# A change to a kernel

A Trainium2 kernel in Tile. Each change is traced through the code before it is run; then its result is given, and at the end why.

## The inputs

From the reference program:

~~~python
kernel_name = 'mk_gnn_ffn_d4_gnn_r16_cf23c2'
~~~

The reference program's inputs, by name, type and shape:

~~~text
x: float32 [625, 512]
src: int32 [10000]
dst: int32 [10000]
edge_weight: float32 [10000]
L0_gnn_W: float32 [512, 512]
L0_gnn_b: float32 [512]
L0_ffn_ln1_g: float32 [512]
L0_ffn_ln1_b: float32 [512]
L0_ffn_Wq: float32 [512, 512]
L0_ffn_bq: float32 [512]
L0_ffn_Wk: float32 [512, 512]
L0_ffn_bk: float32 [512]
L0_ffn_Wv: float32 [512, 512]
L0_ffn_bv: float32 [512]
L0_ffn_Wo: float32 [512, 512]
L0_ffn_bo: float32 [512]
L0_ffn_gate_W: float32 [512, 8]
L0_ffn_gate_b: float32 [8]
L0_ffn_W1: float32 [8, 512, 2048]
L0_ffn_b1: float32 [8, 2048]
L0_ffn_W2: float32 [8, 2048, 512]
L0_ffn_b2: float32 [8, 512]
L1_gnn_W: float32 [512, 512]
L1_gnn_b: float32 [512]
L1_ffn_ln_g: float32 [512]
L1_ffn_ln_b: float32 [512]
L1_ffn_wg_group: float32 [512, 4]
L1_ffn_wg_inner: float32 [4, 512, 8]
L1_ffn_W1: float32 [4, 8, 512, 128]
L1_ffn_b1: float32 [4, 8, 128]
L1_ffn_W2: float32 [4, 8, 128, 512]
L1_ffn_b2: float32 [4, 8, 512]
L1_ffn_gln_g: float32 [4, 512]
L1_ffn_gln_b: float32 [4, 512]
L2_gnn_gate_W: float32 [512, 4]
L2_gnn_gate_b: float32 [4]
L2_gnn_Wl: float32 [4, 2, 512, 512]
L2_gnn_bl: float32 [4, 2, 512]
L2_gnn_Wr: float32 [4, 2, 512, 512]
L2_ffn_W_ih: float32 [4, 2048, 512]
L2_ffn_W_hh: float32 [4, 2048, 512]
L2_ffn_b_ih: float32 [4, 2048]
L2_ffn_b_hh: float32 [4, 2048]
L2_ffn_W_sel: float32 [4, 1536]
L2_ffn_b_sel: float32 [4]
L3_gnn_W1: float32 [512, 1024]
L3_gnn_b1: float32 [1024]
L3_gnn_W2: float32 [1024, 512]
L3_gnn_b2: float32 [512]
L3_ffn_pos_w: float32 [512, 1, 3]
L3_ffn_pos_b: float32 [512]
L3_ffn_qkv_w: float32 [1536, 512]
L3_ffn_qkv_b: float32 [1536]
L3_ffn_wo_w: float32 [512, 512]
L3_ffn_wo_b: float32 [512]
~~~

## The kernel

This version passes the check below. Parts that the changes do not touch are left out, as marked.

~~~python
from contextlib import ExitStack
import concourse.bass as bass
import concourse.tile as tile
from concourse import mybir
from concourse.bass import ds
from concourse._compat import with_exitstack
F32 = mybir.dt.float32
F16 = mybir.dt.float16
BF16 = mybir.dt.bfloat16
I32 = mybir.dt.int32
U32 = mybir.dt.uint32
U16 = mybir.dt.uint16
# ... lines 13 to 15 left out
ET = mybir.EngineType
PSUM = bass.MemoryType.PSUM
DRAM = bass.MemoryType.DRAM
N, D, P, NT = 625, 512, 125, 5
KC = D // 128
HALVES = ((0, 313), (313, 312))
EDGES = 10000
EC = EDGES // P
CAP = 32
EPS = 1e-5
NEG = -3.0e38
FAR = -1.0e30
HEADS = 8
STEPS = 25
BLOCKS = N // STEPS
SLOTS = 128
# ... lines 32 to 37 stand in the diff
        nc = tc.nc
        pool = lambda name, bufs, **k: stack.enter_context(tc.tile_pool(name=name, bufs=bufs, **k))
        self.keep = pool("keep", 1)
        self.dram = pool("scratch", 1, space=DRAM)
        self.stack = stack
        self.open_mid("right")
        part = self.keep.tile([128, 1], F32, name="part")
        nc.gpsimd.iota(part, pattern=[[0, 1]], base=0, channel_multiplier=1,
                       allow_small_or_imprecise_dtypes=True)
        self.ident = self.keep.tile([128, 128], F32, name="ident")
        nc.vector.tensor_scalar(self.ident, self.iota[:, :128], part, None, op0=ALU.is_equal)
        self.ones = self.keep.tile([128, 128], F32, name="ones")
        nc.vector.memset(self.ones, 1.0)
        self.graph = {
            k: self.dram.tile([P, NT, N], F32, name=f"graph_{k}") for k in ("weighted", "mean", "sym")
        }
    def open_mid(self, side):
        self.outer, self.smalls, self.inner = (self.stack.enter_context(ExitStack()) for _ in range(3))
# ... lines 56 to 63 left out
    def weight(self, src, a, behind=None):
        t = self.weights.tile([128, 2048], F32, name="w")
        v = t.rearrange("p (a b) -> p a b", a=a)
        if behind is not None:
# ... lines 68 to 130 left out
    def feature_major(self, ps, dst, src, copy=None):
# ... lines 132 to 170 left out
    def aggregate_T(self, ps, dst, m, h):
        for f in range(KC):
            for i, (n0, w) in enumerate(HALVES):
                pa = ps.tile([128, 512], F32, name="pa")
# ... lines 175 to 178 left out
    def linear(self, out, xT, t, w, start=True, stop=True):
# ... lines 180 to 183 left out
    def linear_T(self, out, xT, n0, w, wt, c, start=True, stop=True):
# ... lines 185 to 188 left out
    def attention(self, qT, kT, v, wo, scale, topk, finish):
        nc, tc = self.nc, self.tc
        PAIRS = HEADS // 2
        turns = [(t, c) for t in range(NT) for c in range(PAIRS)]
        with ExitStack() as st:
            E = st.enter_context
            work = E(tc.tile_pool(name="att", bufs=2))
# ... lines 196 to 200 left out
            state = {}
# ... lines 202 to 246 left out
            def transposes(i, x):
                if not x:
                    state[i] = state[i], work.tile([P, 2, NT, P], F32, name="pT")
# ... lines 250 to 261 left out
            def pv(i):
                t, c = turns[i]
                _, pT = state.pop(i)
                if c == 0:
                    state["oT"] = work.tile([128, PAIRS, P], F32, name="oT")
# ... lines 267 to 305 left out
def graph_and_L0_gnn(C):
    nc, tc, I = C.nc, C.tc, C.ins
    W0, W1 = 512, N - 512
    with ExitStack() as st:
        E = st.enter_context
        pool = E(tc.tile_pool(name="g", bufs=1))
        T = lambda shape, name, dtype=F32: pool.tile(shape, dtype, name=name)
# ... lines 313 to 345 left out
        def sort(t):
# ... lines 347 to 363 left out
            def weights():
                half = lambda i, h: parts[:, t, i].bitcast(U16)[:, h::2]
# ... lines 366 to 379 left out
        bias = C.row_bcast(pool, I["L0_gnn_b"], D, "bias")
# ... lines 381 to 390 left out
        with ExitStack() as st2:
# ... lines 392 to 395 left out
            for t in range(NT):
# ... lines 397 to 401 left out
                for c in range(CAP):
                    hd = hot_dst(hot, where[:, t, 1, c:c + 1])
                    hs = one_hots(hot, where[:, t, 0, c:c + 1], [parts[:, t, k, c:c + 1] for k in range(3)], P)
                    for k in range(4):
                        i = min(k, 1)
                        first, last = c == 0 and k < 2, c == CAP - 1 and k in (0, 3)
# ... lines 408 to 456 left out
        ps = E(tc.tile_pool(name="g_ps2", bufs=3, space=PSUM))
        drow, inv, trow, srow = (T([P, N], k) for k in ("drow", "inv", "trow", "srow"))
        m, sym, m0 = (T([P, NT, N], k) for k in ("m", "sym", "m0"))
        xT = T([128, KC, N], "xT")
# ... lines 461 to 507 left out
        C.stats = C.small.tile([P, NT, 6], F32, name="ln_st")
# ... lines 509 to 518 left out
        for n0, w_ in HALVES:
# ... lines 520 to 537 left out
def L0_ffn(C):
    nc, tc, I = C.nc, C.tc, C.ins
    E8, FF = 8, 2048
    W = lambda name: I["L0_ffn_" + name]
    C.ahead = C.stack.enter_context(ExitStack())
    ahead = C.ahead.enter_context(tc.tile_pool(name="ahead", bufs=1))
    with ExitStack() as st:
# ... lines 545 to 549 left out
        loaded = {}
# ... lines 551 to 562 left out
        C.layernorm(xn, C.x, st=C.stats)
        t_tok = pool.tile([P, NT, D], F32, name="t_tok")
        with ExitStack() as st2:
            apool = st2.enter_context(tc.tile_pool(name="aa", bufs=1))
# ... lines 567 to 570 left out
                xT = apool.tile([128, KC, N], F32, name="xT")
# ... lines 572 to 614 left out
        with ExitStack() as st2:
            E2 = st2.enter_context
            rpool = E2(tc.tile_pool(name="a_r", bufs=1))
            R = lambda shape, name: rpool.tile(shape, F32, name=name)
# ... lines 619 to 715 left out
            work = E2(tc.tile_pool(name="a_work", bufs=2))
            ps_h = E2(tc.tile_pool(name="a_ps_h", bufs=2, space=PSUM))
            ps_y = E2(tc.tile_pool(name="a_ps_y", bufs=1, space=PSUM))
            ps_o = E2(tc.tile_pool(name="a_ps_o", bufs=1, space=PSUM))
# ... lines 720 to 779 left out
def L0_late(C, pool, tT, sel):
    nc, tc = C.nc, C.tc
    E8 = 8
    W = lambda name: C.ins["L0_ffn_" + name]
    with ExitStack() as st:
# ... lines 785 to 795 left out
                po = ps.tile([P, D], F32, name="po")
# ... lines 797 to 801 left out
        ps_o = E(tc.tile_pool(name="al_ps_o", bufs=1, space=PSUM))
# ... lines 803 to 824 left out
    nc, tc, I = C.nc, C.tc, C.ins
# ... lines 826 to 828 left out
        ps = E(tc.tile_pool(name="b_ps", bufs=2, space=PSUM))
        bias = C.row_bcast(pool, I["L1_gnn_b"], D, "bias")
# ... lines 831 to 833 left out
        xT = pool.tile([128, KC, N], F32, name="xT")
# ... lines 835 to 850 left out
def L1_ffn(C):
    nc, tc, I = C.nc, C.tc, C.ins
    G, EX, NG = 4, 8, 5
    ALL, AT = G * EX, 10
    W = lambda name: I["L1_ffn_" + name]
    with ExitStack() as st:
        E = st.enter_context
        pool = E(tc.tile_pool(name="c", bufs=1))
        R = lambda shape, name: pool.tile(shape, F32, name=name)
        ring = E(tc.tile_pool(name="c_w", bufs=RING))
        parts = [(g, q, n) for g in range(G) for q in range(2) for n in ("W1", "W2")]
        loaded = {}
# ... lines 863 to 880 left out
        C.gate_w = C.small.tile([128, KC, 4], F32, name="gate_w", bufs=1)
# ... lines 882 to 889 left out
        lg = pool.tile([P, NT, NG, EX], F32, name="lg")
        nc.vector.memset(lg, FAR)
        part, offs, beyond = R([128, 1], "part"), R([P, NT, G, 2], "offs"), R([P, 2, NT], "beyond")
        small_iota = dict(allow_small_or_imprecise_dtypes=True)
        nc.gpsimd.iota(part, pattern=[[0, 1]], base=0, channel_multiplier=1, **small_iota)
# ... lines 895 to 903 left out
        before = R([P, P], "before")
# ... lines 905 to 918 left out
        def fetch(e):
            fetched[e] = at_pool.tile([SLOTS, D], F32, name="at_e")
            nc.gpsimd.indirect_dma_start(out=fetched[e], out_offset=None, in_=nodes[:, :],
                                         in_offset=bass.IndirectOffsetOnAxis(ap=who[:, e:e + 1], axis=0))
        with tc.tile_pool(name="c_ps", bufs=2, space=PSUM) as ps, tc.tile_pool(name="c_x", bufs=1) as xpool:
# ... lines 924 to 926 left out
            xT = xpool.tile([128, KC, N], F32, name="xT")
# ... lines 928 to 1012 left out
            late, lj, slot = R([P, 4, NT], "late"), R([P, 2, NT], "lj"), R([P, 4, NT], "slot")
# ... lines 1014 to 1030 left out
        work = E(tc.tile_pool(name="c_work", bufs=3))
        ps_t = E(tc.tile_pool(name="c_ps_t", bufs=2, space=PSUM))
        ps_h = E(tc.tile_pool(name="c_ps_h", bufs=2, space=PSUM))
        ps_y = E(tc.tile_pool(name="c_ps_y", bufs=2, space=PSUM))
        ps_g = E(tc.tile_pool(name="c_ps_g", bufs=2, space=PSUM))
        zb = [work.tile([P, NT, D], F32, name="zb", bufs=1), z]
        def inputs(i):
            t, what = divmod(i, 3)
            cols = slice(t * P, (t + 1) * P)
            po = ps_g.tile([P, D], F32, name="pg")
# ... lines 1041 to 1048 left out
        state = {}
        def places(e):
# ... lines 1051 to 1054 left out
            state[e] = work.tile([128, KC, SLOTS], F32, name="xg", bufs=2)
# ... lines 1056 to 1058 left out
        def first(e):
# ... lines 1060 to 1065 left out
            state[e] = work.tile([128, SLOTS], F32, name="hid")
# ... lines 1067 to 1122 left out
def L1_late(C, zT, tf, ss, b1, made):
    nc, tc = C.nc, C.tc
    G, EX = 4, 8
    W = lambda name: C.ins["L1_ffn_" + name]
    with ExitStack() as st:
# ... lines 1128 to 1136 left out
        ps_o = E(tc.tile_pool(name="cl_ps_o", bufs=2, space=PSUM))
        out = pool.tile([P, NT, D], F32, name="out")
        for g in range(G):
            nc.vector.memset(out, 0.0)
            for ex in range(EX):
# ... lines 1142 to 1150 left out
                for t in range(NT):
                    po = ps_o.tile([P, D], F32, name="po")
# ... lines 1153 to 1155 left out
def L2_gnn(C):
    nc, tc, I = C.nc, C.tc, C.ins
    EX = 4
    W = lambda name: I["L2_gnn_" + name]
    with ExitStack() as st:
# ... lines 1161 to 1165 left out
        xT = pool.tile([128, KC, N], F32, name="xT")
# ... lines 1167 to 1193 left out
        work = E(tc.tile_pool(name="d_work", bufs=2))
        ps_h = E(tc.tile_pool(name="d_ps_h", bufs=3, space=PSUM))
        ps_o = E(tc.tile_pool(name="d_ps_o", bufs=4, space=PSUM))
        for e in range(EX):
            wl, wr = (C.weight(W(n)[e, 0].rearrange("(k p) n -> p k n", p=128), KC) for n in ("Wl", "Wr"))
            hT = work.tile([128, KC, N], F32, name="hT")
            for c in range(KC):
                for n0, w in HALVES:
                    ph = ps_h.tile([128, 512], F32, name="ph")
                    C.linear_T(ph[:, :w], aT, n0, w, wl, c, stop=False)
                    C.linear_T(ph[:, :w], xT, n0, w, wr, c, start=False)
                    nc.scalar.activation(hT[:, c, n0:n0 + w], ph[:, :w], AF.Relu,
                                         bias=bl[:, e * 8 + c:e * 8 + c + 1])
# ... lines 1207 to 1209 left out
            for t in range(NT):
                po = ps_o.tile([P, D], F32, name="po")
                C.linear(po, hT, t, wl)
                C.copy(t, hw[:, t], po)
            for t in range(NT):
                po = ps_o.tile([P, D], F32, name="po")
                C.linear(po, hT, t, wr, stop=False)
                C.aggregate(po, m, t, hw, start=False)
                y = work.tile([P, D], F32, name="y")
                nc.vector.tensor_add(y, po, b1[:P])
                nc.scalar.activation(y, y, AF.Relu, scale=gate[:, t, e:e + 1])
# ... lines 1221 to 1223 left out
                    nc.vector.tensor_add(C.x[:, t], C.x[:, t], y)
                    C.seen(t)
def L2_ffn(C):
    nc, tc, I = C.nc, C.tc, C.ins
# ... lines 1228 to 1235 stand in the diff
        E = st.enter_context
        px = E(tc.tile_pool(name="e_px", bufs=1, space=PSUM))
        kept = [px.tile([P, D], F32, name=f"x{t}") for t in range(NT - 1)]
        st1 = E(ExitStack())
        pool = st1.enter_context(tc.tile_pool(name="e", bufs=1))
        wp = [pool.tile([128, KC, 3, 4, 3, 128], BF16, name=f"wp{e}") for e in range(S)]
        def load_whh(dst, e, g, s0, n):
            q = ORDER[g]
            nc.sync.dma_start(dst, W("WhhT")[:, e, s0:s0 + n, q * D:(q + 1) * D])
        def split(raw, e, g, s0, s):
            part = lambda i: wp[e][:, s0 + s, i, :, g].rearrange("p j (u r) -> p u j r", r=32)
# ... lines 1247 to 1249 left out
            nc.scalar.copy(part(0), left)
            nc.vector.tensor_tensor(left, left, part(0), ALU.subtract)
            nc.scalar.copy(part(1), left)
            nc.vector.tensor_tensor(part(2), left, part(1), ALU.subtract)
        halves = [(e, g, s0) for e in range(S) for g in range(3) for s0 in (0, 2)]
        with ExitStack() as st2:
            E2 = st2.enter_context
            p2 = E2(tc.tile_pool(name="e_in", bufs=1))
            xT = p2.tile([128, KC, N], F32, name="xT")
            x4d = C.dram.tile([P, D], F32, name="x4d")
            with tc.tile_pool(name="e_ps", bufs=2, space=PSUM) as ps:
                for t in range(NT - 1):
                    nc.scalar.copy(kept[t], C.x[:, t])
# ... lines 1263 to 1268 stand in the diff
            praw = st4.enter_context(tc.tile_pool(name="e_raw", bufs=2, side="right"))
            pgt = E2(tc.tile_pool(name="e_gt", bufs=2))
            st3 = E2(ExitStack())
            ps = st3.enter_context(tc.tile_pool(name="e_ps1", bufs=2, space=PSUM))
            wx = p2.tile([128, KC, 8], F32, name="wx")
            nc.scalar.dma_start(wx, W("WselT")[:, 8:12])
            wsel = pool.tile([128, 2, 4, 8], F32, name="wsel")
            nc.scalar.dma_start(wsel.rearrange("p a s e -> p (a s) e"), W("WselT")[:, 0:8])
            near = p2.tile([128, 2, 4, S], BF16, name="near")
            nc.vector.tensor_scalar_mul(near, wsel[:, :, :, :S], 0.5)
            nc.vector.tensor_scalar_mul(wsel[:, 1], wsel[:, 1], 0.5)
            b = praw.tile([64, 2, 128], F32, name="raw")
            for i, name in enumerate(("b_ih", "b_hh")):
                nc.scalar.dma_start(b[:, i], W(name))
            nc.vector.tensor_add(b[:, 0], b[:, 0], b[:, 1])
            bsel = p2.tile([128, 1], F32, name="bsel")
# ... lines 1285 to 1287 left out
            rl = pgt.tile([128, HALVES[0][1], 4], F32, name="gt").rearrange("p n c -> p (n c)")
            rows, less = rl[:S, :N + 1], rl[:S, N + 1:2 * N + 1]
            nc.vector.memset(rows[:, 0:1], 0.0)
            for n0, n in HALVES:
                pt = ps.tile([128, 512], F32, name="pt")
                for k in range(KC):
                    nc.tensor.matmul(pt[:S, :n], wx[:, k, :S], xT[:, k, n0:n0 + n], start=k == 0, stop=k == KC - 1)
                nc.vector.tensor_copy(rows[:, 1 + n0:1 + n0 + n], pt[:S, :n])
            nc.vector.scalar_tensor_tensor(less, rows[:, :N], -KEPT, rows[:, 1:], op0=ALU.mult, op1=ALU.add)
            spread = praw.tile([S, 128], F32, name="raw")
            nc.gpsimd.memset(spread, 0.0)
            for e in range(S):
                nc.vector.tensor_copy(spread[:, 32 * e:32 * e + S], C.ident[:S, :S])
            drive = p2.tile([128, N], BF16, name="drive")
            for n0, n in HALVES:
                pt = ps.tile([128, 512], F32, name="pt")
                nc.tensor.matmul(pt[:, :n], spread, less[:, n0:n0 + n], start=True, stop=True)
# ... lines 1305 to 1311 stand in the diff
            lx = pgt.tile([128, HALVES[0][1], 4], F32, name="gt").rearrange("p n c -> p (n c)")[:S, :N + 1]
            nc.vector.tensor_scalar(lx[:, :N], rows[:, 1:], bsel[:S], None, op0=ALU.add)
            nc.vector.memset(lx[:, 0:1], FAR)
            nc.vector.memset(lx[0:1, 0:1], 0.0)
            nc.vector.memset(lx[:, N:], 0.0)
            nc.scalar.dma_start(xl, lx)
# ... lines 1318 to 1320 left out
            ahead, wo = [], [None] * S
            def load(upto):
                while len(ahead) < upto:
                    turn = len(ahead)
                    if turn < 4 * S:
                        q = ORDER[TURNS[turn % 4]]
                        ahead.append(C.weight(W("WihT")[turn // 4, :, q * 512:(q + 1) * 512].rearrange("(k p) n -> p k n", p=128), KC))
                    else:
                        e = turn - 4 * S
                        wo[e] = C.weights.tile([128, 2048], F32, name="w").rearrange("p (k n) -> p k n", k=KC)
                        load_whh(wo[e], e, 3, 0, KC)
                        ahead.append(None)
            cell = p2.tile([128, N, 4], BF16, name="cell")
            def driven(g, gt, n0, n):
                c, x = cell[:, n0:n0 + n], gt[:, :n]
# ... lines 1336 to 1348 stand in the diff
                n = min(n, N - 1 - n0)
                for s in range(4):
                    nc.tensor.matmul(pg[at, :n], near[:, i, s], cell[:, n0:n0 + n, s], start=s == 0, stop=s == 3)
                to = drive[at, n0 + 1:n0 + 1 + n]
                nc.vector.tensor_tensor(to, pg[at, :n], to, ALU.add)
            def bases():
                base = pgt.tile([128, HALVES[0][1], 4], F32, name="gt").rearrange("p n c -> p (n c)")[:, :N + 1]
                nc.vector.tensor_scalar(base[:, :N], drive, bsel, None, op0=ALU.add)
                nc.vector.memset(base[:, N:], 0.0)
# ... lines 1358 to 1376 stand in the diff
                            for k in range(KC):
                                nc.tensor.matmul(pg[:, :n], w[:, k, s * 128:(s + 1) * 128], xT[:, k, n0:n0 + n],
                                                 start=k == 0, stop=k == KC - 1)
                            c = (e * 4 + q) * 4 + s
                            if s % 2:
                                nc.scalar.activation(gt[:, :n, s], pg[:, :n], AF.Identity, scale=2.0 if g == 2 else 1.0,
                                                     bias=(bias_2 if g == 2 else bias)[:, c:c + 1])
                            elif g == 2:
# ... lines 1385 to 1415 stand in the diff
        kept.append(C.x[:, NT - 1])
        with tc.tile_pool(name="e_ps4", bufs=3, space=PSUM) as ps:
            for t in range(NT):
                pt = ps.tile([P, D], F32, name="pt")
                for s in range(KC):
                    nc.tensor.transpose(pt[:, s * 128:(s + 1) * 128], hist[:, 1 + t * P:1 + (t + 1) * P, s], C.ident)
                if t < NT - 1:
                    nc.scalar.copy(C.x[:, t], kept[t])
                    kept[t] = C.x[:, t]
# ... lines 1425 to 1431 stand in the diff
    gxb = [t_([128, S * 4, STEPS, 4], f"gxb{i}") for i in range(2)]
    xlb = [t_([1, S, STEPS + 1], f"xlb{i}") for i in range(2)]
    xvb = [t_([S, S, STEPS + 1], f"xvb{i}") for i in range(2)]
    xrow = t_([1, 8], "xrow")
    gl, gm, gi = t_([S, 8], "gl"), t_([S, 8], "gm"), t_([S, 8], "gi", U32)
    left = t_([128, KC, 2 * GAP + 1], "left")
    hT, r1, r2 = (left[:, :, k * GAP] for k in range(3))
    upper = left.bitcast(BF16)[:, :, 1::2]
    col = t_([128, 16, 3 * GAP + 1], "col")
    ga, go = t_([128, 12], "ga"), t_([128, 4], "go")
    act4, so = t_([128, 4, 4], "act4"), t_([128, 4], "so")
    c2 = act4[:, 3]
    prod = t_([128, 2, 4], "prod")
# ... lines 1445 to 1457 stand in the diff
    ones = C.ones[0:1, 0:S]
    late = "g x a ta b tb ga ifg o to ao pr c so th".split()
    early = "lg mx ix gl gm gs h r hb".split()
    sem = {k: nc.alloc_semaphore(f"lstm_{k}") for k in late + early}
    nums = [getattr(v, "num", v) for v in sem.values()]
    assert nums == list(range(nums[0], nums[0] + len(nums))), nums
    late, early = range(nums[0], nums[len(late)]), range(nums[len(late)], nums[-1] + 1)
# ... lines 1465 to 1488 stand in the diff
                    pool.wait_ge(sem["lg"], 1)
                    pool.sem_clear(late)
                    for k in ("go", "ga0", "cl"):
                        pool.sem_inc(sem[k])
                    pool.wait_ge(sem["ga"], 1)
                    pool.sem_clear(early)
# ... lines 1495 to 1501 stand in the diff
                def logits():
                    pe.wait_ge(sem["x"], 1)
                    pe.matmul(lg, ones, xrow, start=True, stop=False)
                    pe.wait_ge(sem["c"], 1)
                    for s in range(KC):
                        pe.matmul(lg, c2[:, s:s + 1].to_broadcast([128, S]), wsel[:, 1, s], start=False, stop=False)
                    pe.wait_ge(sem["h"], 1)
                    for s in range(KC):
                        m = pe.matmul(lg, hT[:, s:s + 1].to_broadcast([128, S]), wsel[:, 0, s], start=False, stop=s == KC - 1)
                    m.then_inc(sem["lg"])
                def gates(e, out, gs, k):
                    s, i = divmod(k, 3)
                    for j in range(4):
                        m = pe.matmul(out[32 * j:32 * j + 2 * GAP + 1], upper[:, s],
                                      wp[e][:, s, i, j, gs[0]:gs[1]].rearrange("p g n -> p (g n)"), start=k == 0, stop=k == 11,
                                      skip_group_check=True)
                        yield m
                def opened(e, ss):
                    for s in ss:
                        for j in range(4):
                            m = pe.matmul(po[32 * j:32 * j + 1].rearrange("p (u r) -> p u r", r=32), left[:, s, 0:1],
                                          wo[e][:, s].rearrange("p (u j r) -> p j u r", u=4, j=4)[:, j],
                                          start=s == 0, stop=s == KC - 1, skip_group_check=True)
                    return m
                def tree(reg, k, to):
                    pe.br_lt(reg, 2, on_true=name(k + "01"), on_false=name(k + "23"))
                    with body(k + "01"):
                        pe.br_lt(reg, 1, on_true=name(to(0)), on_false=name(to(1)))
                    yield
                    with body(k + "23"):
                        pe.br_lt(reg, 3, on_true=name(to(2)), on_false=name(to(3)))
                    yield
                def guessed(e):
                    with body(f"guess{e}"):
                        logits()
                        pe.br(name(f"first{e}"))
                    with body(f"first{e}"):
                        opened(e, (0,))
                        pe.wait_ge(sem["hb"], 1)
                        for k in range(10):
                            list(gates(e, pa, (0, 2), k))
                        pe.wait_ge(sem["ix"], 1)
                        pe.reg_load(cell, ix[0:1, 0:1])
                        pe.br_eq(cell, e, on_true=name(f"rest{e}"), on_false=name("missed"))
                    with body(f"rest{e}"):
                        pe.wait_ge(sem["cl"], 1).then_inc(sem["cl"], -1)
                        for k in (10, 11):
                            ms = list(gates(e, pa, (0, 2), k))
                        ms[-1].then_inc(sem["a"])
                        for k in range(12):
# ... lines 1552 to 1578 stand in the diff
                    if u == STEPS - 1 and b < BLOCKS - 2:
                        m.then_inc(free[b % 2][1])
                    act.wait_ge(sem["ga"], 2)
                    act.activation(act4[:, 0:3].rearrange("p g s -> p (g s)"), ga, AF.Tanh, scale=0.5).then_inc(sem["ifg"])
                    act.wait_ge(sem["ao"], 1)
# ... lines 1584 to 1589 stand in the diff
                dve.memset(gi.bitcast(F32), 0.0).then_inc(sem["g"])
                dve.tensor_copy(xrow[:, :S], xlb[0][:, :, 0]).then_inc(sem["x"])
                dve.memset(c2, 0.0).then_inc(sem["c"])
                dve.memset(so, 0.0).then_inc(sem["so"])
                wait("so")
# ... lines 1595 to 1601 stand in the diff
                        dve.tensor_tensor(hT, th, so, ALU.mult).then_inc(sem["h"])
                        wait("h")
                        dve.tensor_tensor(r1, hT, upper[:, :, 0], ALU.subtract).then_inc(sem["r"])
                        wait("r")
                        dve.tensor_tensor(r2, r1, upper[:, :, GAP], ALU.subtract).then_inc(sem["hb"])
                        wait("lg")
                        dve.max(mx, lg).then_inc(sem["mx"])
                        dve.scalar_tensor_tensor(gl[:, :S], lg[:, :S], KEPT, xvb[b % 2][:, :, ds(u + 1, 1)].rearrange("p i u -> p (i u)"),
                                                 op0=ALU.mult, op1=ALU.add).then_inc(sem["gl"])
                        wait("mx")
                        dve.max_index(ix, mx, lg).then_inc(sem["ix"])
# ... lines 1613 to 1618 left out
                        cell = nc.values_load(ix[0:1, 0:1], engines=(ET.DVE,), min_val=0, max_val=S - 1,
                                              skip_runtime_bounds_check_because="the argmax of four")
                        dve.tensor_copy(col[:, :, 3 * GAP], gxs[:, ds(cell, 1), :, ds(u, 1), :].rearrange("p a g u c -> p (a g) (u c)")
# ... lines 1622 to 1624 left out
                        dve.transpose(col[:, :8, :32], pa.rearrange("p (b r) -> p b r", r=32)).then_inc(sem["ta"])
# ... lines 1626 to 1628 left out
                        dve.transpose(col[:, 8:12, :32], pb.rearrange("p (b r) -> p b r", r=32)).then_inc(sem["tb"])
# ... lines 1630 to 1632 left out
                        dve.transpose(col[:, 12:, :32], po.rearrange("p (s r) -> p s r", r=32)).then_inc(sem["to"])
                        wait("ce").then_inc(sem["ce"], -1)
                        wait("ifg")
                        dve.scalar_tensor_tensor(prod, act4[:, 0:2], 1.0, act4[:, 2:4], op0=ALU.add, op1=ALU.mult
                                                 ).then_inc(sem["pr"])
                        wait("to")
                        dve.tensor_tensor(go, col[:, 12:, 0], col[:, 12:, 3 * GAP], ALU.add).then_inc(sem["ao"])
                        wait("pr")
                        dve.scalar_tensor_tensor(c2, prod[:, 1], 0.5, prod[:, 0], op0=ALU.mult, op1=ALU.add
                                                 ).then_inc(sem["c"])
                    if b < BLOCKS - 2:
                        dve.sem_inc(free[b % 2][0])
# ... lines 1645 to 1651 stand in the diff
    W = lambda name: I["L3_gnn_" + name]
    K2 = 8
    with ExitStack() as st:
        E = st.enter_context
        pool = E(tc.tile_pool(name="f", bufs=1))
        ps = E(tc.tile_pool(name="f_ps", bufs=2, space=PSUM))
# ... lines 1658 to 1660 left out
        part = lambda n, j: (W(n)[:, j * 512:(j + 1) * 512] if n == "W1" else W(n)[j * 512:(j + 1) * 512, :]
                             ).rearrange("(k p) n -> p k n", p=128)
        w1 = [C.weight(part("W1", j), KC, xn[0:1, NT - 1, 0:1]) for j in range(2)]
        w2 = [C.weight(part("W2", 0), KC, xn[0:1, NT - 1, 0:1])]
# ... lines 1665 to 1669 left out
        for j in range(2):
            for c in range(4):
                for n0, w in HALVES:
                    ph = ps.tile([128, 512], F32, name="pa")
                    C.linear_T(ph[:, :w], aT, n0, w, w1[j], c)
                    nc.scalar.activation(hT[:, j * 4 + c, n0:n0 + w], ph[:, :w], AF.Relu,
                                         bias=b1[:, j * 4 + c:j * 4 + c + 1])
        w2.append(C.weight(part("W2", 1), KC))
        hw = pool.tile([P, NT, D], F32, name="hw")
        for t in range(NT):
            po = ps.tile([P, D], F32, name="po")
# ... lines 1681 to 1683 left out
        for t in range(NT):
            po = ps.tile([P, D], F32, name="po")
# ... lines 1686 to 1690 left out
def L3_ffn(C):
    nc, tc, I = C.nc, C.tc, C.ins
    W = lambda name: I["L3_ffn_" + name]
    with ExitStack() as st:
# ... lines 1695 to 1699 left out
        with tc.tile_pool(name="h_ps", bufs=2, space=PSUM) as ps:
# ... lines 1701 to 1705 left out
            xT = pool.tile([128, KC, N], F32, name="xT")
# ... lines 1707 to 1709 left out
            pb = C.columns(pool, ps, W("pos_b").rearrange("(k p) -> k p", p=128), KC, "pb")
# ... lines 1711 to 1720 left out
            for j, dst in enumerate((qT, kT)):
                w = C.weight(W("qkv_wT")[:, j * 512:(j + 1) * 512].rearrange("(k p) n -> p k n", p=128), KC)
                for c in range(KC):
                    for n0, n in HALVES:
                        pq = ps.tile([128, 512], F32, name="pq")
                        C.linear_T(pq[:, :n], yT, n0, n, w, c)
                        nc.scalar.activation(dst[:, c, n0:n0 + n], pq[:, :n], AF.Identity,
                                             bias=col[:, j * 4 + c:j * 4 + c + 1])
# ... lines 1729 to 1736 left out
        def finish(t, out):
            for half in range(2):
                part = C.x[:, t, half * 256:(half + 1) * 256]
# ... lines 1740 to 1745 left out
    C = Ctx(tc, ins, out, ctx)
    for phase in PHASES:
        phase(C)
def laid_out(inputs):
    import numpy as np
    a = {k: np.asarray(v) for k, v in inputs.items()}
    put = lambda name, v: a.__setitem__(name, np.ascontiguousarray(v))
# ... lines 1753 to 1781 left out
~~~

## The check

Each version is built for the chip and then run in the instruction-level simulator with its race detector on. The run must end, and the outputs must be finite and agree with the reference within bounds. A version can fail by a data race, a semaphore race, a deadlock, NaN or inf, wrong values, a read of memory that it has not written, or a refusal by the build. The simulator fills memory that was never written with NaN and refuses most reads of bytes that still belong to an earlier tile. Tile gives a tile its slot at its first write; tiles of one tag take their slots in the order in which the code first writes them, while other ready work may be reordered; a deadlock over slots is found when the kernel is built.

## Change 1, to the kernel above

~~~diff
--- before.py
+++ after.py
@@ -32,6 +32,9 @@
 RING = 6
 GAP = 11
 KEPT = 0.45
+BEFORE = 7 * STEPS
+BEHIND = (N - BEFORE) // 3
+LATER = tuple((c, e, g, s, k) for c in range(3) for e in range(4) for g in (1, 3) for s in range(KC) for k in range(KC))
 class Ctx:
     def __init__(self, tc, ins, out, stack):
         self.tc, self.nc, self.ins, self.out = tc, tc.nc, ins, out
@@ -1228,8 +1231,9 @@
     S = 4
     W = lambda name: I["L2_ffn_" + name]
     ORDER = (0, 1, 3, 2)
-    TURNS = (0, 2, 3, 1)
+    TURNS = (0, 2, 1, 3)
     gx = C.dram.tile([S, 4, 128, N * 4], F32, name="gx")
+    xTd = C.dram.tile([KC, 128, N], F32, name="xTd")
     xl = C.dram.tile([S, N + 1], F32, name="xl")
     xv = C.dram.tile([S, S, N + 1], F32, name="xv")
     with ExitStack() as st:
@@ -1263,6 +1267,7 @@
                 nc.scalar.dma_start(x4d, C.x[:, NT - 1])
                 C.normed(C.x)
                 C.feature_major(ps, xT, C.x)
+            nc.sync.dma_start(xTd.rearrange("k p n -> p k n"), xT)
             C.inner.close()
             C.smalls.close()
             st4 = E(ExitStack())
@@ -1305,7 +1310,7 @@
                 nc.vector.tensor_copy(drive[:, n0:n0 + n], pt[:, :n])
             pt = ps.tile([128, 512], F32, name="pt")
             nc.tensor.transpose(pt[:, :64], b[:, 0], C.ident[:64, :64])
-            bias = p2.tile([128, 64], F32, name="bias")
+            bias = pool.tile([128, 64], F32, name="bias")
             nc.vector.tensor_copy(bias, pt[:, :64])
             bias_2 = p2.tile([128, 64], F32, name="bias_2")
             nc.vector.tensor_scalar_mul(bias_2, bias, 2.0)
@@ -1336,13 +1341,11 @@
                 if g == 0:
                     nc.scalar.activation(c, x, AF.Tanh, scale=0.5)
                     return
-                if g == 3:
-                    nc.scalar.activation(c, c, AF.Tanh, scale=0.5)
                 nc.scalar.activation(x, x, AF.Tanh, scale=0.5)
-                if g == 2:
-                    nc.vector.scalar_tensor_tensor(c, c, 1.0, x, op0=ALU.add, op1=ALU.mult)
-                else:
-                    nc.vector.scalar_tensor_tensor(c, x, 1.0, c, op0=ALU.add, op1=ALU.mult)
+                nc.vector.scalar_tensor_tensor(c, c, 1.0, x, op0=ALU.add, op1=ALU.mult)
+            def bent(n0, n):
+                c = cell[:, n0:n0 + n]
+                nc.scalar.activation(c, c, AF.Tanh, scale=0.5)
             def share(e, i, n0, n):
                 pg = ps.tile([128, 512], F32, name="pg")
                 at = slice(32 * e, 32 * e + S)
@@ -1358,19 +1361,29 @@
                 for e in range(S):
                     nc.scalar.dma_start(xv[e], base[32 * e:32 * e + S])
             waiting = []
+            def turned():
+                nonlocal waiting
+                due, waiting = waiting, []
+                for f, *then in due:
+                    f()
+                    if then:
+                        waiting.append(tuple(then))
+            taken = 0
             load(1)
             for e in range(S):
                 for r, g in enumerate(TURNS):
                     q = ORDER[g]
                     turn = e * 4 + r
                     w = ahead[turn]
+                    whole = g in (0, 2)
                     pieces = []
-                    for half in halves[turn * 2:turn * 2 + 2]:
+                    for half in halves[taken:taken + (3 if whole else 1)]:
                         raw = praw.tile([128, 2, D], F32, name="raw")
                         load_whh(raw, *half, 2)
                         pieces += [(raw, *half, s) for s in range(2)]
+                    taken += len(pieces) // 2
                     load(turn + 3)
-                    for n0, n in HALVES:
+                    for n0, n in HALVES if whole else ((0, BEFORE),):
                         gt = pgt.tile([128, HALVES[0][1], 4], F32, name="gt")
                         for s in range(4):
                             pg = ps.tile([128, 512], F32, name="pg")
@@ -1385,31 +1398,31 @@
                                 nc.vector.tensor_scalar(gt[:, :n, s], pg[:, :n], bias[:, c:c + 1], 2.0, op0=ALU.add, op1=ALU.mult)
                             else:
                                 nc.vector.tensor_scalar(gt[:, :n, s], pg[:, :n], bias[:, c:c + 1], None, op0=ALU.add)
-                            if s % 2 and pieces:
+                            if pieces and (s % 2 or (whole and s)):
                                 split(*pieces.pop(0))
-                            if s == 2:
-                                due, waiting = waiting, []
-                                for f, then in due:
-                                    f()
-                                    waiting += then
-                        part = {2: 1, 3: 0}.get(g)
-                        then = [] if part is None else [(lambda a=(e, part, n0, n): share(*a), [(bases, [])] if n0 and turn == 4 * S - 2 else [])]
-                        if g != 1:
-                            waiting.append((lambda a=(g, gt, n0, n): driven(*a), then))
+                            if s == 2 or (not whole and s != 1 and e == S - 1):
+                                turned()
+                        if g == 0:
+                            waiting.append((lambda a=(g, gt, n0, n): driven(*a),))
+                        elif whole:
+                            waiting.append((lambda a=(g, gt, n0, n): driven(*a), lambda a=(e, 1, n0, n): share(*a),
+                                            lambda a=(n0, n): bent(*a), lambda a=(e, 0, n0, n): share(*a))
+                                           + ((bases,) if e == S - 1 and n0 else ()))
                         nc.sync.dma_start(gx[e, g, :, n0 * 4:(n0 + n) * 4], gt[:, :n].rearrange("p n c -> p (n c)"))
-                    if len(halves) == 2 * turn + 2:
+                    assert not pieces
+                    if taken == len(halves) and wo[3] is None:
                         st4.close()
                         last = E(tc.tile_pool(name="e_wo", bufs=1, side="right"))
                         wo[3] = last.tile([128, KC, D], F32, name="wo3")
                         load_whh(wo[3], 3, 3, 0, KC)
-            for f, _ in waiting:
-                f()
+            while waiting:
+                turned()
             load(4 * S + 3)
             outer = C.outer
         hist = E(tc.tile_pool(name="e_hist2", bufs=1, side="right")).tile([128, N + 1, KC], F32, name="hist")
         state = st1.enter_context(tc.tile_pool(name="e_state", bufs=1))
         with tc.tile_pool(name="e_ps3", bufs=1, space=PSUM) as ps:
-            recurrence(C, state, ps, wp, wo, wsel, gx, xl, xv, hist)
+            recurrence(C, state, ps, wp, wo, wsel, gx, xl, xv, hist, xTd, W("WihT"), bias, ORDER)
         st1.close()
         C.open_mid("left")
         nc.sync.dma_start(C.x[:, NT - 1], x4d)
@@ -1425,7 +1438,7 @@
                 nc.vector.tensor_add(C.x[:, t], kept[t], pt)
                 C.seen(t)
     outer.close()
-def recurrence(C, pool, ps, wp, wo, wsel, gx, xl, xv, hist):
+def recurrence(C, pool, ps, wp, wo, wsel, gx, xl, xv, hist, xTd, wih, bias, order):
     nc, tc = C.nc, C.tc
     S = 4
     t_ = lambda shape, name, dtype=F32: pool.tile(shape, dtype, name=name)
@@ -1445,13 +1458,16 @@
     th = t_([128, 4], "th")
     mx, ix = t_([S, 8], "mx"), t_([S, 8], "ix", U32)
     pa = ps.tile([128, 256], F32, name="pa")
-    pb = ps.tile([128, 128], F32, name="pb")
+    pbl = ps.tile([128, 256], F32, name="pb")
+    pb, lg = pbl[:, :128], pbl[0:S, 128:136]
     po = ps.tile([128, 128], F32, name="po")
-    spare = ps.tile([128, 512], F32, name="spare")
-    lg = spare[0:S, 0:8]
+    acc = ps.tile([128, 512], F32, name="acc")
+    later = acc[:, :BEHIND]
+    wslot, xslot = t_([128, 128], "wslot"), t_([128, BEHIND], "xslot")
+    stage = t_([128, BEHIND, 4], "stage")
     nc.vector.memset(left, 0.0)
     nc.vector.memset(act4, 0.0)
-    for t in (pa, pb, po):
+    for t in (pa, pbl, po, acc):
         nc.vector.memset(t, 0.0)
     nc.vector.memset(xrow, FAR)
     nc.vector.memset(gl, FAR)
@@ -1465,24 +1481,65 @@
     for k in ("cl", "go", "ga0", "ce"):
         sem[k] = nc.alloc_semaphore(f"lstm_{k}")
     loaded = [nc.alloc_semaphore(f"lstm_dma{i}") for i in range(2)]
+    slot, used, out, kept = (nc.alloc_semaphore(f"lstm_{k}") for k in ("slot", "used", "out", "kept"))
     free = [[nc.alloc_semaphore(f"lstm_free_{k}{i}") for k in ("dve", "act")] for i in range(2)]
     def fetch(b):
-        return (nc.sync.dma_start(gxb[b % 2].rearrange("p a u c -> p a (u c)"),
-                                  gx[:, :, :, b * STEPS * 4:(b + 1) * STEPS * 4].rearrange("s q p f -> p (s q) f")),
-                nc.sync.dma_start(xvb[b % 2], xv[:, :, b * STEPS:(b + 1) * STEPS + 1]),
-                nc.sync.dma_start(xlb[b % 2], xl[:, b * STEPS:(b + 1) * STEPS + 1].rearrange("(o i) n -> o i n", o=1)))
-    fetch(0)
+        for a in (0, 2):
+            yield nc.sync.dma_start(gxb[b % 2][:, 4 * a:4 * a + 8].rearrange("p a u c -> p a (u c)"),
+                                    gx[a:a + 2, :, :, b * STEPS * 4:(b + 1) * STEPS * 4].rearrange("s q p f -> p (s q) f"))
+        yield nc.sync.dma_start(xvb[b % 2], xv[:, :, b * STEPS:(b + 1) * STEPS + 1])
+        yield nc.sync.dma_start(xlb[b % 2], xl[:, b * STEPS:(b + 1) * STEPS + 1].rearrange("(o i) n -> o i n", o=1))
+    list(fetch(0))
     nc.scalar.activation(th[0:1, 0:1], C.ones[0:1, 0:1], AF.Tanh)
     with tc.tile_critical():
         with nc.Block() as block:
             @block.sync
             def _(sync):
-                for b in range(1, BLOCKS):
+                def block_of(b):
                     if b >= 2:
                         for f in free[b % 2]:
                             sync.wait_ge(f, b // 2)
+                    if b * STEPS >= BEFORE:
+                        sync.wait_ge(kept, 32 * 8 * ((b * STEPS - BEFORE) // BEHIND + 1))
                     for d in fetch(b):
                         d.then_inc(loaded[b % 2], 16)
+                        yield
+                def bring(j):
+                    c, e, g, s, k = LATER[j]
+                    q = order[g]
+                    nc.sync.dma_start(wslot, wih[e, k * 128:(k + 1) * 128, q * 512 + s * 128:q * 512 + (s + 1) * 128]).then_inc(slot, 16)
+                    n0 = BEFORE + c * BEHIND
+                    nc.sync.dma_start(xslot, xTd[k, :, n0:n0 + BEHIND]).then_inc(slot, 16)
+                def put(j):
+                    c, e, g, s, k = LATER[j]
+                    n0 = BEFORE + c * BEHIND
+                    for p in (0, 64):
+                        nc.sync.dma_start(gx[e, g, p:p + 64, n0 * 4:(n0 + BEHIND) * 4],
+                                          stage[p:p + 64].rearrange("p n c -> p (n c)")).then_inc(kept, 16)
+                        yield
+                bring(0)
+                sync.sem_inc(slot)
+                after = list(block_of(1)) and []
+                for n in range(len(LATER)):
+                    sync.wait_ge(used, n + 1)
+                    if n + 1 < len(LATER):
+                        sync.sem_clear(slot)
+                        bring(n + 1)
+                    b, u = divmod(n, STEPS)
+                    if u == 1 and b:
+                        after.append(block_of(b + 1))
+                    if after and next(after[0], True):
+                        after.pop(0)
+                    if n % 4 == 3:
+                        sync.wait_ge(out, (n + 1) // 4)
+                    if n % 16 == 15:
+                        after.insert(0, put(n))
+                    if n + 1 < len(LATER):
+                        sync.sem_inc(slot)
+                for a in after:
+                    list(a)
+                for b in range((len(LATER) - 2) // STEPS + 2, BLOCKS):
+                    list(block_of(b))
             @block.gpsimd
             def _(pool):
                 with pool.Fori(0, N):
@@ -1495,7 +1552,8 @@
                     pool.sem_inc(sem["ce"])
             @block.tensor
             def _(pe):
-                name = lambda k: f"lstm_pe_{k}"
+                loop = 0
+                name = lambda k: f"lstm_pe{loop}_{k}"
                 body = lambda k: nc.body(name(k), valid_engines=[ET.PE])
                 cell = pe.alloc_register("lstm_cell")
                 guess = pe.alloc_register("lstm_guess")
@@ -1552,27 +1610,32 @@
                             ms = list(gates(e, pb, (2, 3), k))
                         ms[-1].then_inc(sem["b"])
                         opened(e, range(1, KC)).then_inc(sem["o"])
-                        pe.matmul(spare[:, 128:384], C.ident, wo[0][:, 0, :256], start=True, stop=True)
+                        if loop:
+                            pe.matmul(acc[:, :256], C.ident, wo[0][:, 0, :256], start=True, stop=True)
+                        else:
+                            pe.wait_ge(slot, 33)
+                            pe.matmul(later, wslot, xslot, start=False, stop=True, skip_group_check=True).then_inc(used)
                         pe.wait_ge(sem["g"], 1)
                         pe.reg_load(guess, gi[e:e + 1, 0:1])
                         pe.br(name("next"))
                 pe.wait_ge(sem["g"], 1)
                 pe.reg_load(guess, gi[0:1, 0:1])
-                with pe.Fori(0, N):
-                    for half in enumerate(tree(guess, "guess", lambda e: f"guess{e}")):
-                        for e in (2 * half[0], 2 * half[0] + 1):
-                            guessed(e)
-                    with body("missed"):
-                        again = tree(cell, "again", lambda e: f"first{e}")
+                for loop, turns in enumerate((len(LATER), N - len(LATER))):
+                    with pe.Fori(0, turns):
+                        for half in enumerate(tree(guess, "guess", lambda e: f"guess{e}")):
+                            for e in (2 * half[0], 2 * half[0] + 1):
+                                guessed(e)
+                        with body("missed"):
+                            again = tree(cell, "again", lambda e: f"first{e}")
+                            next(again)
                         next(again)
-                    next(again)
-                    nc.switch_bb(name("next"))
+                        nc.switch_bb(name("next"))
             @block.scalar
             def _(act):
                 for n in range(N):
                     b, u = divmod(n, STEPS)
                     if b and not u:
-                        act.wait_ge(loaded[b % 2], 48 * ((b + 1) // 2))
+                        act.wait_ge(loaded[b % 2], 64 * ((b + 1) // 2))
                     act.wait_ge(sem["ga0"], 1).then_inc(sem["ga0"], -1)
                     act.copy(xrow[:, :S], xlb[b % 2][:, :, u + 1]).then_inc(sem["x"])
                     m = act.copy(hist[:, n], hT)
@@ -1584,6 +1647,14 @@
                     act.activation(so, go, AF.Sigmoid).then_inc(sem["so"])
                     act.wait_ge(sem["c"], 1)
                     act.activation(th, c2, AF.Tanh, scale=0.5).then_inc(sem["th"])
+                    if n < len(LATER) and n % 4 == 3:
+                        c, e, g, s, k = LATER[n]
+                        if n >= 16 and s == 0:
+                            act.wait_ge(kept, 32 * (n // 16))
+                        act.wait_ge(used, n + 1)
+                        q = (e * 4 + order[g]) * 4 + s
+                        act.activation(stage[:, :, s], later, AF.Identity, bias=bias[:, q:q + 1])
+                        act.activation(later, C.ones[:, 0:1].to_broadcast([128, BEHIND]), AF.Copy, scale=0.0).then_inc(out)
             @block.vector
             def _(dve):
                 wait = lambda k, n=1: dve.wait_ge(sem[k], n)
@@ -1595,7 +1666,7 @@
                 dve.memset(th, 0.0).then_inc(sem["th"])
                 for b in range(BLOCKS):
                     if b:
-                        dve.wait_ge(loaded[b % 2], 48 * ((b + 1) // 2))
+                        dve.wait_ge(loaded[b % 2], 64 * ((b + 1) // 2))
                     gxs = gxb[b % 2].rearrange("p (e g) u c -> p e g u c", e=S)
                     with dve.Fori(0, STEPS) as u:
                         wait("th")
@@ -1645,7 +1716,7 @@
                 wait("th")
                 dve.tensor_tensor(hist[:, N], th, so, ALU.mult)
         nc.gpsimd.drain()
-        for k in list(sem.values()) + loaded + free[0] + free[1]:
+        for k in list(sem.values()) + loaded + free[0] + free[1] + [slot, used, out, kept]:
             nc.gpsimd.sem_clear(k)
 def L3_gnn(C):
     nc, tc, I = C.nc, C.tc, C.ins
~~~

### Trace

1. Hunks in order.
- Constants: `BEFORE` = 175, `BEHIND` = (625−175)//3 = 150, `LATER` has 3·4·2·4·4 = 384 entries.
- `TURNS` becomes (0, 2, 1, 3). New DRAM tile `xTd`, filled from `xT`.
- `bias` moves from `p2` to `pool`.
- `driven` loses its g == 3 arm; `bent` is new; `turned` replaces the two-level list.
- `taken` steps through `halves`; gates 1 and 3 compute only columns 0..174 up front.
- `recurrence` gets `xTd`, `wih`, `bias`, `order`.
- PSUM: `lg` moves into the tile of `pb`; `spare` becomes `acc`. SBUF gains `wslot`, `xslot`, `stage`.
- New semaphores `slot`, `used`, `out`, `kept`; `fetch` is now four DMAs, so `loaded` thresholds go from 48 to 64.
- The sync stream gains `bring`, `put` and a 384-trip loop; PE is split into two Fori loops (384 and 241); ACT gains an evacuation every fourth step.

2. Does `halves` run out of step with `pieces`? Per e the turns take 3, 3, 1, 1 = 8 halves. `halves` has 4·3·2 = 24, so it is exhausted after e = 2, and e = 3 slices an empty list. A whole gate has 6 pieces, popped at s = 1, 2, 3 in two column halves. A partial gate has 2, popped at s = 1, 3. `assert not pieces` holds. At e = 2, r = 3, `wo[3]` is None, so `st4` closes once; the later load fills only `wo[0..2]`.

3. Does the staged queue keep order on `cell`? For e = 0, gate 2's first half (A) is driven during its second half (B). Gate 1 then runs share A and drives B; gate 3 runs bent A and share B; the next e's gate 0 runs the second share A and bent B. The next `driven` for A is queued after that, and for B after its share. For e = 3 the calls at s = 0, 2, 3 reach `bases` within gate 3, when the gt slot of gate 1 can be released. The shares feed `drive` and then `xv`, read into `gl` for guesses; `pe.br_eq(cell, e, ...)` corrects a wrong one.

4. Deferred gates: LATER runs k innermost, so four matmuls fill `later` for one (c, e, g, s). `start=False` onto zeros: the PSUM page of the Trainium skill says a matmul without the first flag adds where the written bit is set and overwrites where it is clear, so zero is a safe seed. `nc.vector.memset(t, 0.0)` covers `acc`, and ACT's Copy with scale 0.0 restores zero. Four k, then Identity with `bias[:, q:q+1]`: the same sum as the up-front code for gates 1 and 3. The write is F32, legal for ACT into PSUM, and 150 columns fit a bank.

5. `stage` and `kept`: `put(15)` is issued at n = 16 and 17, giving 32. ACT at n = 19 (s = 0) waits `kept` ≥ 32·1 before overwriting `stage`. For b = 7 the sync waits 256, eight puts. By n = 151, put(143) has also been issued, so could its increments help reach 256? ACT at n = 131 waited for 256, then raised `out`, and the sync needs `out` beyond that before n = 144. So the first 256 had landed. The same chain covers b = 13 (512); for b = 19, 768 is the total of all 24 puts.

6. Block fetches: at n = 26, block_of(2) is queued and waits for `free[0]` ≥ 1, which step 24 releases. The last queued is block_of(16) at n = 376; the tail range starts at (382)//25 + 2 = 17. No block is skipped. Four DMAs of 16 give 64.

7. `slot`, by hand. `bring(0)` adds 16 + 16, `sync.sem_inc(slot)` makes 33. PE in step 0: `pe.wait_ge(slot, 33)`, then the matmul with `then_inc(used)`. Sync: `sync.wait_ge(used, 1)`, `sync.sem_clear(slot)`, `bring(1)`, and later `sync.sem_inc(slot)`. PE in step 1 again executes `pe.wait_ge(slot, 33)`. What stops that wait from seeing the old 33? PE's wait does not decrement, unlike `pe.wait_ge(sem["cl"], 1).then_inc(sem["cl"], -1)`. Between the two, PE waits for x, c, h, hb, ix, cl and g. These come from DVE, ACT and the gpsimd stream; none waits for sync's clear. Sync signals DVE and ACT only by `loaded` at block starts and by `kept`, not in step 1. So nothing orders the clear of trip 0 before PE's wait of trip 1. With the clear late, that wait passes on 33 left from trip 0, and PE uses old weights or slots being overwritten. In real time the clear is probably well ahead, but only by time. The gpsimd clears are different: PE waits for `cl`, raised after `pool.sem_clear(late)`.

8. `acc` at the loop boundary. At n = 383 ACT waits `used` ≥ 384, reads `later` and zeroes it, after `th` is raised. PE at step 384 has `loop` = 1 and writes `acc[:, :256]` without any wait on `out`. Its inputs reach back to ACT's `th` of step 383, issued before those two activations. ACT's `x` of step 384 is first needed by logits of step 385. So these overlapping PSUM accesses are unordered as well, a data race, but 383 steps later than step 7's place.

9. `lg` in the bank of `pb`. In step n+1 the matmul `pe.matmul(lg, ones, xrow, start=True, stop=False)` needs only `x`, raised early by ACT in step n; the wait for `c` comes after it. DVE's `dve.transpose(col[:, 8:12, :32], pb...)` of step n reads the same bank, quadrant 0 included. PE's wait for `g` would order them only if `g` is raised after that transpose. The line raising `g` is left out, so this conflict is possible and not settled by printed lines. Within a step, DVE's lg reads precede `ix`, which PE awaits before writing `pb`.

10. Remaining checks. `wslot` and `xslot` are written under `used` and read under 33, apart from step 7. `xTd` and the early part of `gx` are written before the critical section. All four new semaphores are cleared at the end. The SBUF growth is about 3.5 KB in `e_state`; the total cannot be formed here.

11. Weighing. The unordered clear of `slot` stands in printed lines, holds on every schedule and first arises at step 1. The `acc` race is also printed but comes at step 384; the `lg`/`pb` bank conflict could come slightly earlier, yet rests on an unseen line. The forecast is a semaphore race on `slot`, with a data race as the nearest alternative.

Verdict before the run: it fails with a semaphore race (chance of passing: 17 in 100).

### Result

The version failed with a data race.

~~~text
PsumBankConflict: PSUM bank conflict (core 0): PE WRITE(pb_17687) and the earlier DVE READ(pb_17687) both use PSUM bank 5, partitions 0-31, and nothing orders them: the earlier instruction is DVE instruction #1705 and engine PE is only synchronized with DVE instructions through #1701.
Prior Instruction I-27059 : DVE StreamTranspose wait:S[lstm_b]>=1 out=[dt.float32@col_17677_set+272:[[544, 128], [34, 4], [1, 32]]] in=[dt.float32@pb_17687_set:[[256, 128], [1, 128]]]  update:S[lstm_tb]++1
Current Instruction I-19963 :  PE Matmult wait:S[lstm_x]>=1 out=[dt.float32@pb_17687_set+128:[[256, 4], [1, 8]]] in=[dt.float32@xrow_17672_set:[[8, 1], [1, 8]], dt.float32@ones_76_set:[[128, 1], [1, 4]]] start_tensor_calc=True stop_tensor_calc=False tile_size=(32, 32) tile_position=(0, 0) 
~~~

## Trying a fix

Step 9 found this: `lstm_x` alone gates the PE matmul that writes `lg` in bank 5, while DVE #1705 still reads `pb` there and PE knows DVE only through #1701. The repair awaits `c` first, and mends the like gaps of steps 7 and 8.

~~~diff
--- before.py
+++ after.py
@@ -1482,5 +1482,5 @@
         sem[k] = nc.alloc_semaphore(f"lstm_{k}")
     loaded = [nc.alloc_semaphore(f"lstm_dma{i}") for i in range(2)]
-    slot, used, out, kept = (nc.alloc_semaphore(f"lstm_{k}") for k in ("slot", "used", "out", "kept"))
+    slot, used, out, kept, told = (nc.alloc_semaphore(f"lstm_{k}") for k in ("slot", "used", "out", "kept", "told"))
     free = [[nc.alloc_semaphore(f"lstm_free_{k}{i}") for k in ("dve", "act")] for i in range(2)]
     def fetch(b):
@@ -1519,5 +1519,5 @@
                         yield
                 bring(0)
-                sync.sem_inc(slot)
+                sync.sem_inc(told)
                 after = list(block_of(1)) and []
                 for n in range(len(LATER)):
@@ -1536,5 +1536,5 @@
                         after.insert(0, put(n))
                     if n + 1 < len(LATER):
-                        sync.sem_inc(slot)
+                        sync.sem_inc(told)
                 for a in after:
                     list(a)
@@ -1560,6 +1560,6 @@
                 def logits():
                     pe.wait_ge(sem["x"], 1)
+                    pe.wait_ge(sem["c"], 1)
                     pe.matmul(lg, ones, xrow, start=True, stop=False)
-                    pe.wait_ge(sem["c"], 1)
                     for s in range(KC):
                         pe.matmul(lg, c2[:, s:s + 1].to_broadcast([128, S]), wsel[:, 1, s], start=False, stop=False)
@@ -1612,7 +1612,9 @@
                         opened(e, range(1, KC)).then_inc(sem["o"])
                         if loop:
+                            pe.wait_ge(out, len(LATER) // 4)
                             pe.matmul(acc[:, :256], C.ident, wo[0][:, 0, :256], start=True, stop=True)
                         else:
-                            pe.wait_ge(slot, 33)
+                            pe.wait_ge(told, 1).then_inc(told, -1)
+                            pe.wait_ge(slot, 32)
                             pe.matmul(later, wslot, xslot, start=False, stop=True, skip_group_check=True).then_inc(used)
                         pe.wait_ge(sem["g"], 1)
@@ -1717,5 +1719,5 @@
                 dve.tensor_tensor(hist[:, N], th, so, ALU.mult)
         nc.gpsimd.drain()
-        for k in list(sem.values()) + loaded + free[0] + free[1] + [slot, used, out, kept]:
+        for k in list(sem.values()) + loaded + free[0] + free[1] + [slot, used, out, kept, told]:
             nc.gpsimd.sem_clear(k)
 def L3_gnn(C):
~~~

DVE raises `c` after its transpose of `pb`, so the `lg` matmul now follows that read. PE takes each `told` away, and the sync stream raises it only after clearing `slot`, so a stale 32 cannot pass. The wait for `out` at 96 covers the last ACT accesses of `acc`. New risks are one more semaphore and some ordering in the 384 trips, or the values, that the first fault hid. No wait forms a cycle. Chance of passing: 77 in 100.

The patched version failed with a data race.

~~~text
RaceCondition: Single-core race (core 0)
WRITE(acc_17689) without proper synchronization with prior op READ(acc_17689) which is Activation instruction #1177, but this WRITE is only synchronized with Activation instructions through #1174.
Prior Instruction I-21104 : ACT Activation wait:S[lstm_used]>=4 out=[dt.float32@stage_17692_set:[[600, 128], [4, 150]]] in=[dt.float32@acc_17689_set:[[512, 128], [1, 150]], dt.float32@bias_16578_set+4:[[64, 128], [1, 1]], 1, 0] func=ActivationFunctionType.Identity 
Current Instruction I-21105 : ACT Activation out=[dt.float32@acc_17689_set:[[512, 128], [1, 150]]] in=[dt.float32@ones_76_set:[[128, 128], [0, 150]], 0, 0, 0] func=ActivationFunctionType.Copy  update:S[lstm_out]++1
~~~

### A second try, on top of the first

The `pb` conflict is gone, and a fault that it hid now shows. Activation #1177 reads `later` in `acc` into `stage` after `lstm_used` reaches 4, which is step n = 3. The next ACT instruction, I-21105, zeroes the same 150 columns and is synchronized with Activation instructions only through #1174. Change 1 wrote the pair back to back: the Identity activation raises no semaphore and the Copy waits for none, and in the check issue order on ACT does not guard this read against the write that follows. A repair can signal the read's completion and make the Copy wait for it. Counting both instructions in `out` needs no further semaphore: the read makes it 2(n // 4) + 1, the Copy 2(n // 4) + 2. The sync wait becomes (n + 1) // 2, and PE's final wait 384 // 2 = 192.

~~~diff
--- before.py
+++ after.py
@@ -1532,5 +1532,5 @@
                         after.pop(0)
                     if n % 4 == 3:
-                        sync.wait_ge(out, (n + 1) // 4)
+                        sync.wait_ge(out, (n + 1) // 2)
                     if n % 16 == 15:
                         after.insert(0, put(n))
@@ -1612,5 +1612,5 @@
                         opened(e, range(1, KC)).then_inc(sem["o"])
                         if loop:
-                            pe.wait_ge(out, len(LATER) // 4)
+                            pe.wait_ge(out, len(LATER) // 2)
                             pe.matmul(acc[:, :256], C.ident, wo[0][:, 0, :256], start=True, stop=True)
                         else:
@@ -1656,5 +1656,6 @@
                         act.wait_ge(used, n + 1)
                         q = (e * 4 + order[g]) * 4 + s
-                        act.activation(stage[:, :, s], later, AF.Identity, bias=bias[:, q:q + 1])
+                        act.activation(stage[:, :, s], later, AF.Identity, bias=bias[:, q:q + 1]).then_inc(out)
+                        act.wait_ge(out, 2 * (n // 4) + 1)
                         act.activation(later, C.ones[:, 0:1].to_broadcast([128, BEHIND]), AF.Copy, scale=0.0).then_inc(out)
             @block.vector
~~~

The Copy now starts only after the read has completed, in every one of the 96 evacuations. At n = 3 the sync stream needs 2, which only the Copy reaches, and at n = 383 it needs 192, as PE does from step 384. The next increment of `out` follows `told`, so it is ordered after the sync wait. What remains uncertain lies further on: the handover of `stage` to the stores, the block fetches and the final values, none of which has been run to its end. Chance of passing: 80 in 100.

The patched version passed the check.

The run confirms that the check finds no race left and the values agree; on a chip the patched version was not run. The patch cures both reported faults. It gives up the early start of the `xrow` matmul. No run tested the `told` and `out` hunks of the first try alone. PE's wait for 192 could stand once, before the second loop. "Raises it only after clearing `slot`" is false of the first raise, which follows `bring(0)`.

## Why change 1 failed

The deciding rule for the first fault is in the PSUM page of the Trainium skill: two engines on one bank and quadrant at once raise `PSUM_COLLISION`, disjoint columns included, and colliding reads mostly get wrong data. A chip would be harmed whenever the two overlap in time; how often is not run. In the kernel before the change `lg = spare[0:S, 0:8]` lay in a tile apart from `pb`, and two live tiles never share a bank.

The wait for `c` suffices because DVE raises it after the transpose in its strict FIFO stream.

The rule for the second fault is the check's: inside the critical section, a write by a compute instruction of ACT or DVE over elements that an earlier compute instruction of the same engine reads needs a wait or an explicit drain that covers that read's completion. A semaphore raised by the read gives such a wait, and so does one raised by a later compute instruction of that engine: the message counts instructions ("only synchronized with Activation instructions through #1174"). The kernel before the change had neither `later` nor its evacuation. Whether a chip would be harmed by that pair was not run.

The trace in hindsight. Step 9 named the first pair but closed it as "possible and not settled by printed lines", and step 11 ranked it below `slot`. The printed list `"g x a ta b tb ga ifg ..."` puts `g` before `tb`, which pointed to an early `g`; the raising line itself is not printed.

Step 11 allowed that this conflict "could come slightly earlier", yet set it aside for the unseen line. The printed order gives the earlier place: in step 1 `logits()` opens with the `xrow` matmul, while `pe.wait_ge(slot, 33)` stands near the end of `rest`. "Holds on every schedule" is right of the missing order alone; the harm that step 7 describes needs a late clear.

The hazards of steps 7 and 8 are real in the code, but no run showed either, since the first try mended both beforehand. The second fault was in no step. Step 8 says that ACT "reads `later` and zeroes it" and asks only about PE; step 4 takes the zeroing for granted. The order between those two ACT instructions was never questioned, and it is missing from n = 3 on.

To carry over. When a change moves a PSUM operand into another tile's bank, take its first write in the next iteration and check that a wait before it covers the other engine's last access to any column of that bank and quadrant. Rank two candidate races by where their instructions stand within the step. Inside a critical section, check neighbouring instructions of one engine on the same bytes as well.
